# A change to a kernel

A Trainium2 kernel in raw Bass. Each change is traced through the code before it is run; then its result is given, and at the end why.

## The inputs

From the reference program:

~~~python
kernel_name = 'mk_vit_tower_cls_d2_tok_img768_r4_c0331a'
~~~

The reference program's inputs, by name, type and shape:

~~~text
x: float32 [4, 3, 64, 64]
cls_tok: float32 [1, 1, 192]
L0_tok_W0: float32 [64, 48]
L0_tok_b0: float32 [64]
L0_tok_W1: float32 [64, 192]
L0_tok_b1: float32 [64]
L0_tok_W2: float32 [64, 768]
L0_tok_b2: float32 [64]
L0_tok_Wf: float32 [192, 192]
L0_tok_bf: float32 [192]
L0_tok_idx0: int32 [4096]
L0_tok_idx1: int32 [1024]
L0_tok_idx2: int32 [256]
L0_attn_sc_token: float32 [1, 196, 192]
L0_attn_W_qkv: float32 [192, 576]
L0_attn_W_proj: float32 [192, 192]
L0_attn_b_proj: float32 [192]
L0_ffn_phi: float32 [192, 32, 32]
L0_ffn_scale: float32 [1]
L0_ffn_w1: float32 [32, 192, 768]
L0_ffn_b1: float32 [32, 768]
L0_ffn_w2: float32 [32, 768, 192]
L0_ffn_b2: float32 [32, 192]
L1_attn_w_in: float32 [576, 192]
L1_attn_b_in: float32 [576]
L1_attn_w_sf: float32 [576, 3]
L1_attn_b_sf: float32 [576]
L1_attn_h: float32 [48, 512]
L1_attn_norm_w: float32 [192]
L1_attn_w_out: float32 [192, 192]
L1_attn_b_out: float32 [192]
L1_ffn_router_w: float32 [192, 8]
L1_ffn_wi: float32 [8, 192, 768]
L1_ffn_wo: float32 [8, 768, 192]
~~~

## The kernel

This version passes the check below. Parts that the changes do not touch are left out, as marked.

~~~python
from contextlib import ExitStack
import concourse.bass as bass
from concourse import mybir
STAGES = 5
P = 128
B = 4
D = 192
DC = 2
DK = D // DC
NP_ = 256
JT = NP_ // P
TAIL = B * JT
NT = TAIL + 1
L = NP_ + 1
QUAD = 32
LN_EPS = 1e-5
F32 = mybir.dt.float32
# ... lines 18 to 22 left out
ds = bass.ds
def bc(ap, axis, n):
    v = ap.unsqueeze(axis)
    return v.broadcast_to([*v.shape[:axis], n, *v.shape[axis + 1:]])
class Core:
    def __init__(self, nc, ctx):
        self.nc, self.ctx = nc, ctx
        self.in_stage, self.stage_sems = False, []
        self.ps = ctx.enter_context(nc.psum_tensor("banks", [P, 8, 512], F32))
        self.ident = self.sb("ident", [P, P])
        self.h = self.sb("h", [P, NT, D])
        self.xn = self.sb("xn", [P, NT, D])
        self.xt = self.sb("xt", [DK, DC, NT * P])
        self.stats = self.sb("stats", [P, NT, 6])
        self.mv = self.sb("mv", [P, NT, 2])
        self.veps = self.sb("veps", [P, NT])
        self.half = self.sb("half", [P, NT])
# ... lines 40 to 45 stand in the diff
        return (ctx or self.ctx).enter_context(self.nc.sbuf_tensor(name, shape, dt))
    def sem(self, name):
        s = self.nc.alloc_semaphore(name=name)
# ... lines 49 to 54 stand in the diff
        self.stats = k.sem(f"{tag}_norm_stats")
        self.moments = k.sem(f"{tag}_norm_moments")
        self.veps = k.sem(f"{tag}_norm_veps")
        self.rstd = k.sem(f"{tag}_norm_rstd")
        self.normed = k.sem(f"{tag}_norm_normed")
        self.turned = k.sem(f"{tag}_norm_turned")
        self.xt_ready = k.sem(f"{tag}_norm_xt_ready")
    def vector(self, dve):
# ... lines 63 to 69 left out
        dve.tensor_scalar(k.veps[:, :], k.mv[:, :, 1], LN_EPS, None, ALU.add).then_inc(self.veps, 1)
# ... lines 71 to 78 left out
    def tensor(self, pe, src_ready=None):
        k = self.k
        src_ready = src_ready or self.normed
        for t in range(NT):
            pe.wait_ge(src_ready, t + 1)
            for c in range(DC):
                at = (t % 2) * 2 * P + c * P
                mm = pe.transpose(k.ps[0:DK, t // 2, at:at + P], k.xn[:, t, c * DK:(c + 1) * DK],
                                  k.ident[:, :])
            mm.then_inc(self.turned, 1)
    def scalar(self, act):
        k = self.k
        for g in range((NT + 1) // 2):
            n = min(2, NT - 2 * g)
            act.wait_ge(self.turned, 2 * g + n)
            act.activation(
                k.xt[:, :, 2 * g * P:(2 * g + n) * P].rearrange("p c (t q) -> p t c q", t=n),
                k.ps[0:DK, g, 0:2 * n * P].rearrange("p (t c q) -> p t c q", t=n, c=DC),
                ACT.Copy).then_inc(self.xt_ready, 1)
NORM_BANKS = (NT + 1) // 2
E_TOK = 64
G_TOK = 16
FEAT = (3, 12, 48)
# ... lines 102 to 107 stand in the diff
        idx0 = sb("idx0", [P, 32], I32)
        idx1 = sb("idx1", [P, 8], I32)
        idx2 = sb("idx2", [P, 2], I32)
        g0 = sb("g0", [P, 2, G_TOK, B * 3])
        g1 = sb("g1", [P, 8, B * 12])
        g2 = sb("g2", [P, 2, B * 48])
        g0b = sb("g0b", [P, 2, B, G_TOK * 3])
        g1b = sb("g1b", [P, B, 8 * 12])
        w0 = sb("w0", [48, E_TOK])
        w1 = sb("w1", [96, 2, E_TOK])
# ... lines 118 to 148 stand in the diff
                sp.dma_start(idx2[:, :], a["idx2"]).then_inc(idx_in, 16)
                sp.dma_start(idx1[:, :], a["idx1"]).then_inc(idx_in, 16)
                sp.dma_start(idx0[:, :], a["idx0"]).then_inc(idx_in, 16)
                sp.dma_start(k.ident[:, :], a["ident"]).then_inc(k.s_ident, 16)
                phi.load(sp)
                sp.dma_start(w2[:, :, :], a["tw2"]).then_inc(w_in, 16)
                sp.dma_start(w1[:, :, :], a["tw1"]).then_inc(w_in, 16)
# ... lines 156 to 165 stand in the diff
                for dst, src, loaded in k.preload:
                    sp.dma_start(dst, src).then_inc(loaded, 16)
                sp.wait_ge(cls_in, 16 * B)
            @block.gpsimd
            def _(pool):
# ... lines 171 to 211 stand in the diff
                pe.wait_ge(phi.ss_r, 1)
                for b in range(B):
                    mm = pe.transpose(ps[0:96, 5, b * P:(b + 1) * P],
                                      g1b[:, b, :], k.ident[:, :])
                mm.then_inc(tr1, 1)
                pe.wait_ge(xt1, 1)
                for c in range(2):
                    mm = pe.matmul(ps[0:E_TOK, 2, 256:512].rearrange("p (b t) -> p b t", b=B),
# ... lines 220 to 303 stand in the diff
        @block.sync
        def _(sp):
            for b in range(B):
                sp.dma_start(out[b, 1:L, :].rearrange("(j p) d -> p j d", p=P),
                             k.h[:, JT * b:JT * (b + 1), :]).then_inc(stored, 16)
                sp.dma_start(out[b, 0:1, :], k.h[QUAD * b:QUAD * b + 1, TAIL, :]).then_inc(stored, 16)
            sp.wait_ge(stored, 16 * 2 * B)
HEADS = 12
DH = D // HEADS
# ... lines 313 to 338 left out
def stage_attn(k, a):
    nc, ps = k.nc, k.ps
    with ExitStack() as st:
        def sb(name, shape, dt=F32):
            return k.sb(name, shape, dt, st)
# ... lines 344 to 351 left out
        nm = sb("nm", [P, 2, JT, P])
        qa = sb("qa", [P, 2, NP_])
        pt = sb("pt", [P, 4, 2, 2, L])
        oc = sb("oc", [P, 2, L])
        rinv = sb("rinv", [P, 2, JT, HG4])
        rwide = sb("rwide", [P, 2, JT, P])
        ot = sb("ot", [P, 2, HC, NP_])
# ... lines 359 to 370 left out
        scored_t, exped, cls_in, pv = (k.sem(f"attn_{n}") for n in ("scores_t", "exp", "cls_columns", "pv"))
# ... lines 372 to 376 left out
        with nc.Block() as block:
            @block.gpsimd
            def _(pool):
# ... lines 380 to 389 left out
                for n in range(CHUNKS):
                    b, c = n // HC, n % HC
                    for i in range(4):
# ... lines 393 to 399 left out
                        pool.tensor_copy(pt[0:kr, s % 4, :, :, NP_],
                                         pct[0:kr, t:t + 2, at:at + 2].rearrange("p t g -> p g t")
                                         ).then_inc(cls_in, 1)
# ... lines 403 to 405 left out
                    pool.tensor_copy(clso[:, b, c:c + 1], oc[:, n % 2, NP_:L]).then_inc(clso_r, 1)
                widen(CHUNKS - 1)
            @block.tensor
            def _(pe):
# ... lines 410 to 493 left out
                def values(n, i):
                    b, c, s = n // HC, n % HC, 4 * n + i
                    pe.wait_ge(exped, s + 1)
                    pe.wait_ge(cls_in, s + 1)
# ... lines 498 to 518 left out
                def spread(n):
                    pe.wait_ge(rwide_r, n + 1)
                    for j in range(JT):
                        mm = pe.matmul(ps[:, 7, NP_ + j * P:NP_ + (j + 1) * P], rwide[:, n % 2, j, :],
                                       k.ident[:, :], start=True, stop=True)
                    mm.then_inc(rinv_b, 1)
# ... lines 525 to 572 left out
            def _(act):
                act.wait_ge(k.s_attn_w, 16 * N_ATTN_W)
                act.wait_ge(v3_m, 1)
                for c in range(HC):
                    act.wait_ge(ksc_m, c + 1)
                    act.activation(kt[:, c, :, L:NK], bc(ps[:, 5 + c, 0:SC], 1, B), ACT.Identity,
                                   bias=k.one_row[:, 0:1]).then_inc(ksc_r, 1)
                act.wait_ge(ones_r, 1)
                act.activation(vt[0:99, 3 * B, :].rearrange("p (h v) -> p h v", v=VW)[:, :, 0:DH],
                               ps[0:99, 5, 256:256 + D].rearrange("p (h v) -> p h v", v=DH),
                               ACT.Copy).then_inc(v3_r, 1)
                for g in range(B):
                    act.wait_ge(norm.turned, 2 * g + 2)
                    act.activation(xq[:, :, g, 0:NP_].rearrange("p c (t q) -> p t c q", t=JT),
                                   ps[0:DK, g, :].rearrange("p (t c q) -> p t c q", t=JT, c=DC),
                                   ACT.Copy).then_inc(xq_r, 1)
                act.wait_ge(norm.turned, NT)
                cls = ps[0:DK, B, 0:2 * P].rearrange("p (c q) -> p c q", c=DC)[:, :, 0:P:QUAD]
                act.activation(xq[:, :, :, NP_], cls, ACT.Copy).then_inc(xq_r, 1)
                act.activation(k.x2[:, :, :, 0], cls, ACT.Copy).then_inc(x2_r, 1)
                for b in range(B):
                    for c in range(HC):
                        act.wait_ge(q_m, b * HC + c + 1)
                        act.activation(qt[:, c, b, :], ps[:, c, 0:L], ACT.Copy,
                                       scale=DH ** -0.5).then_inc(q_r, 1)
                    act.wait_ge(v_m, b + 1)
                    act.activation(
                        vt[:, 3 * b:3 * b + 2, :].rearrange("p t (h v) -> p t h v", v=VW)[:, :, :, 0:DH],
                        ps[:, 6, 0:JT * D].rearrange("p (t h v) -> p t h v", t=JT, v=DH),
                        ACT.Copy).then_inc(v_r, 1)
                act.wait_ge(nmc_r, 1)
                act.activation(pcr[:, :], ps[:, 6, 0:NK], ACT.Exp, bias=nmc[:, 0:1]).then_inc(pcr_r, 1)
                act.wait_ge(pct_m, 1)
                act.activation(pct[:, 0:2, :], ps[:, 7, 0:2 * P].rearrange("p (t q) -> p t q", t=2),
                               ACT.Copy).then_inc(pct_r, 1)
                act.activation(pct[0:99, 2:4, :], ps[0:99, 7, 2 * P:4 * P].rearrange("p (t q) -> p t q", t=2),
                               ACT.Copy).then_inc(pct_r, 1)
                for n in range(CHUNKS):
# ... lines 611 to 623 left out
                    act.activation(oc[:, n % 2, :], ps[:, 6, 0:L], ACT.Copy).then_inc(oc_r, 1)
            @block.vector
            def _(dve):
# ... lines 627 to 630 left out
                for b in range(B):
                    for c in range(HC):
                        dve.wait_ge(k_m, b * HC + c + 1)
                        dve.tensor_scalar(kt[:, c, b, 0:L], ps[:, 3 + c, 0:L], k.one_row[:, 0:1], None,
                                          ALU.add).then_inc(k_r, 1)
# ... lines 636 to 640 left out
                dve.tensor_tensor(qc[:, :, :, :], bc(k.head_mask[:, :, :], 2, B),
                                  bc(qt[:, :, :, NP_], 3, QUAD), ALU.mult).then_inc(qc_r, 1)
# ... lines 643 to 650 left out
                def less_max(n):
                    dve.wait_ge(mrow, n + 1)
                    dve.tensor_tensor(qa[:, n % 2, :], qt[:, n % HC, n // HC, 0:NP_], ps[:, 7, 0:NP_],
                                      ALU.add).then_inc(qa_r, 1)
# ... lines 655 to 659 left out
                for n in range(CHUNKS + 1):
                    for i in range(4):
# ... lines 662 to 668 left out
                        if i == 2 and n >= 1:
                            m = n - 1
                            dve.wait_ge(rinv_b, m + 1)
                            dve.tensor_tensor(ot[:, m // HC % 2, m % HC, :], oc[:, m % 2, 0:NP_],
                                              ps[:, 7, NP_:2 * NP_], ALU.mult).then_inc(ot_r, 1)
                        if i == 3 and n >= 1 and n % HC == 0:
# ... lines 675 to 677 left out
                            dve.tensor_tensor(hh, hh, ps[:, 7, 0:JT * D].rearrange("p (j d) -> p j d", j=JT),
                                              ALU.add).then_inc(h_r, 1)
# ... lines 680 to 687 left out
                dve.tensor_tensor(k.h[:, TAIL, :], k.h[:, TAIL, :], ps[:, 5, 0:D],
                                  ALU.add).then_inc(h_r, 1)
def layout_attn(i):
# ... lines 691 to 706 left out
    return {
# ... lines 708 to 711 left out
        "one_row": (row % QUAD == DH).astype(np.float32).reshape(P, 1),
# ... lines 713 to 718 left out
R = P // SL
EC = EX // R
L2_TINY = 1e-24
def alloc_soft(k, a, st):
    k.phi = k.sb("phi", [DK, DC, ES], F32, st)
# ... lines 724 to 727 left out
    k.scale = k.sb("soft_scale", [P, 1], F32, st)
# ... lines 729 to 735 left out
class Phi:
    def __init__(self, k, a, sb):
# ... lines 738 to 744 left out
        self.wide = sb("phi_factor", [DK, ES])
        self.sq_r, self.ss_m, self.ss_r, self.ssm_r, self.rn_r, self.rs_r, self.diag_r, self.wide_m, self.wide_r = (
            k.sem(f"phi_{n}") for n in ("squares", "ss", "ss_copied", "ss_max", "rnorm", "rnorm_scaled",
                                        "diag", "spread", "factor"))
    def load(self, sp):
        k = self.k
        sp.dma_start(k.phi[:, :, :], self.a["phi"]).then_inc(k.s_phi, 16)
        sp.dma_start(k.scale[:, :], self.a["sscale"].broadcast_to([P, 1])).then_inc(k.s_phi, 16)
    def squares(self, act):
        act.wait_ge(self.k.s_phi, 32)
        for d in range(DC):
            act.activation(self.sq[:, d, :], self.k.phi[:, d, :], ACT.Square).then_inc(self.sq_r, 1)
    def column_sums(self, pe, bank):
        k = self.k
        pe.wait_ge(k.s_ones, 1)
        pe.wait_ge(self.sq_r, DC)
        for e in range(EC):
            for d in range(DC):
                mm = pe.matmul(k.ps[:, bank, e:e + 1], self.sq[:, d, e * P:(e + 1) * P], k.ones[0:DK, 0:1],
                               start=d == 0, stop=d == DC - 1)
        mm.then_inc(self.ss_m, 1)
    def copy_sums(self, act, bank):
        act.wait_ge(self.ss_m, 1)
        act.activation(self.ss[:, :], self.k.ps[:, bank, 0:EC], ACT.Copy).then_inc(self.ss_r, 1)
# ... lines 769 to 775 left out
    def diagonals(self, act):
        k = self.k
        act.wait_ge(self.rn_r, 1)
        act.activation(self.rs[:, :], self.rn[:, :], ACT.Copy, scale=k.scale[:, 0:1]).then_inc(self.rs_r, 1)
        act.wait_ge(self.rs_r, 1)
        act.wait_ge(k.s_ident, 16)
        for e in range(EC):
            act.activation(self.diag[:, e, :], k.ident[:, :], ACT.Copy, scale=self.rs[:, e:e + 1]
                           ).then_inc(self.diag_r, 1)
    def spread(self, pe, bank):
        k = self.k
        pe.wait_ge(self.diag_r, EC)
        for c in range(2):
            mm = pe.matmul(k.ps[0:DK, bank + c, :], k.ones[:, 0:DK],
                           self.diag[:, 4 * c:4 * c + 4, :].rearrange("p e q -> p (e q)"), start=True, stop=True)
        mm.then_inc(self.wide_m, 1)
    def copy_factor(self, act, bank):
        act.wait_ge(self.wide_m, 1)
# ... lines 794 to 804 stand in the diff
    with ExitStack() as st:
        slots = k.sb("slots", [DK, DC, EX, B * SL], F32, st)
        cwt = k.sb("combine_t", [P, EC, NT * P], F32, st)
        cst = k.sb("expert_share_t", [EX, NT * P], F32, st)
        soft_dispatch(k, a, slots, cwt, cst)
        soft_experts(k, a, slots, cwt, cst)
def soft_dispatch(k, a, slots, cwt, cst):
    nc, ps = k.nc, k.ps
    ORDER = [TAIL, *range(TAIL)]
# ... lines 814 to 816 left out
    with ExitStack() as st:
        def sb(name, shape, dt=F32):
            return k.sb(name, shape, dt, st)
# ... lines 820 to 846 left out
        with nc.Block() as block:
            @block.sync
            def _(sp):
# ... lines 850 to 853 left out
                sp.dma_start(dwb[:, :, :], bass.AP(tensor=cls_rows.tensor, offset=0,
# ... lines 855 to 857 left out
            def _(pool):
# ... lines 859 to 870 left out
            def _(pe):
                def turn_x(n):
                    t, bank = ORDER[n], 4 + n % 4
# ... lines 874 to 876 left out
                    for c in range(DC):
                        at = c * P
                        mm = pe.transpose(ps[0:DK, bank, at:at + P], k.xn[:, t, c * DK:(c + 1) * DK], k.ident[:, :])
                    mm.then_inc(turned, 1)
                def logits(n):
# ... lines 882 to 885 left out
                    for c in range(2):
                        for d in range(DC):
                            mm = pe.matmul(ps[:, 2 * (n % 2) + c, :], k.xt[:, d, t * P:(t + 1) * P],
                                           k.phi[:, d, c * 512:(c + 1) * 512], start=d == 0, stop=d == DC - 1)
# ... lines 890 to 938 left out
            def _(act):
                def copy_xt(n):
                    t, bank = ORDER[n], 4 + n % 4
                    act.wait_ge(turned, n + 1)
                    act.activation(k.xt[:, :, t * P:(t + 1) * P],
                                   ps[0:DK, bank, 0:2 * P].rearrange("p (c q) -> p c q", c=DC),
                                   ACT.Copy).then_inc(xt_r, 1)
                def exps(n):
# ... lines 947 to 950 left out
                    act.activation(f0[:, t, :], me[:, t, :], ACT.Exp, bias=ngm[:, t:t + 1]).then_inc(f0_r, 1)
                def factors(n):
                    t = ORDER[n]
                    act.wait_ge(zi_r, n + 1)
                    act.activation(f0[:, t, :], f0[:, t, :], ACT.Copy, scale=zi[:, t:t + 1]).then_inc(f_r, 1)
                    act.activation(fs[:, t, :], fs[:, t, :], ACT.Copy, scale=zi[:, t:t + 1]).then_inc(cs_r, 1)
                def copy_cwt(n):
                    t = ORDER[n]
                    act.wait_ge(cw_t, n + 1)
                    for c in range(2):
                        act.activation(cwt[:, 4 * c:4 * c + 4, t * P:(t + 1) * P],
                                       ps[:, 4 + c, :].rearrange("p (e q) -> p e q", e=4),
                                       ACT.Copy).then_inc(cwt_r, 1)
# ... lines 964 to 974 left out
                for c in range(3):
                    w = min(512, NT * P - c * 512)
                    act.activation(cst[:, c * 512:c * 512 + w], ps[0:EX, c, 0:w],
                                   ACT.Copy).then_inc(cst_r, 1)
            @block.vector
            def _(dve):
# ... lines 981 to 986 left out
                dve.tensor_scalar(vmin[:, :], k.mv[:, :, 1], L2_TINY, L2_TINY * LN_EPS, ALU.mult,
                                  ALU.add).then_inc(vmin_r, 1)
# ... lines 989 to 1007 left out
                def weights(n):
# ... lines 1009 to 1011 left out
                    dve.tensor_reduce(se[:, t, :], e3, AXX, ALU.add).then_inc(se_r, 1)
# ... lines 1013 to 1025 left out
                def copy_slots(m):
# ... lines 1027 to 1031 left out
                    dve.scalar_tensor_tensor(
# ... lines 1033 to 1036 left out
                        ALU.mult, ALU.add).then_inc(sl_r, 1)
# ... lines 1038 to 1045 left out
def soft_experts(k, a, slots, cwt, cst):
    nc, ps = k.nc, k.ps
    with ExitStack() as st:
# ... lines 1049 to 1054 left out
        with nc.Block() as block:
            @block.sync
            def _(sp):
# ... lines 1058 to 1063 left out
            def _(pe):
# ... lines 1065 to 1105 left out
            def _(act):
                with act.Fori(0, EC) as i:
                    for r in range(R):
                        for j in range(HJ):
                            if j % 3 == 0:
                                act.wait_ge(l1, (i * R + r) * 2 + j // 3 + 1)
                            ins = act.activation(
                                hid[:, r % 2, j, :],
                                ps[:, 2 * (r % 2) + j // 3, (j % 3) * P:(j % 3 + 1) * P], ACT.Gelu,
                                bias=k.b1[:, ds(i * R + r, 1), j])
# ... lines 1116 to 1118 left out
            def _(dve):
# ... lines 1120 to 1127 left out
                for g in range(TAIL // 2):
                    dve.wait_ge(comb, 2 * g + 2)
                    hh = k.h[:, 2 * g:2 * g + 2, :].rearrange("p t d -> p (t d)")
                    dve.tensor_tensor(hh, hh, ps[:, g, 0:2 * D], ALU.add).then_inc(added, 1)
                for b in range(B):
                    dve.wait_ge(comb_c, b + 1)
                    hh = k.h[QUAD * b:QUAD * b + 1, TAIL, :]
                    dve.tensor_tensor(hh, hh, ps[QUAD * b:QUAD * b + 1, 4, 0:D],
                                      ALU.add).then_inc(added, 1)
# ... lines 1137 to 1149 left out
NG = NH // HG
# ... lines 1151 to 1159 left out
        def sb(name, shape):
            return k.sb(f"hy_{name}", shape, F32, st)
# ... lines 1162 to 1185 left out
def hyena_inputs(k, a, x):
    nc, ps = k.nc, k.ps
    with ExitStack() as st:
        def sb(name, shape, dt=F32):
            return k.sb(name, shape, dt, st)
# ... lines 1191 to 1199 left out
        w_in, pad, um, ur, c0, c1, c2, tm, xr, cls_m, cls_r = (
# ... lines 1201 to 1203 left out
        with nc.Block() as block:
            @block.sync
            def _(sp):
                for dst, n in ((win[:, :, :], "hwin"), (bin_[:, :], "hbin"), (wsf[:, :, :], "hwsf"),
                               (bsf[:, :], "hbsf"), (pick[:, :, :, :], "hpick")):
                    sp.dma_start(dst, a[n]).then_inc(w_in, 16)
# ... lines 1210 to 1222 left out
            def _(pool):
# ... lines 1224 to 1226 left out
            def _(pe):
                norm.tensor(pe)
                pe.wait_ge(w_in, 80)
# ... lines 1230 to 1275 left out
            def _(act):
                norm.scalar(act)
                act.wait_ge(pad, 1)
                def bias(q):
                    if q >= 2:
                        act.wait_ge(c2, q - 1)
                    for c in range(3):
# ... lines 1283 to 1287 left out
                        act.activation(dst, src, ACT.Identity, bias=bin_[:, q:q + 1]).then_inc(ur, 1)
                def turned(q):
# ... lines 1290 to 1292 left out
                    for j in range(JT):
                        act.activation(
                            dst[:, j, (q % 2) * 384:(q % 2 + 1) * 384].rearrange(order, b=B, i=CH),
                            ps[:, 6 + j, 0:384].rearrange("p (b n i) -> p b n i", b=B, i=CH),
                            ACT.Copy).then_inc(xr, 1)
# ... lines 1298 to 1305 left out
                act.activation(x.x1c[:, :], ps[:, 5, P:P + CH * B], ACT.Copy).then_inc(cls_r, 1)
# ... lines 1307 to 1310 left out
                act.activation(x.vc[:, :], ps[:, 5, P:P + CH * B], ACT.Copy).then_inc(cls_r, 1)
            @block.vector
            def _(dve):
                norm.vector(dve)
                dve.wait_ge(w_in, 80)
                dve.wait_ge(pad, 1)
                for q in range(UC):
                    dve.wait_ge(ur, 3 * q + 3)
                    o = uc[:, q - 2, :, :] if q >= 2 else u0[:, q, :, :]
                    dve.tensor_scalar(o, u[:, q % 2, :, 0:L], wsf[:, q, 0:1], bsf[:, q:q + 1],
                                      ALU.mult, ALU.add).then_inc(c0, 1)
                    dve.wait_ge(c0, q + 1)
                    dve.scalar_tensor_tensor(o, u[:, q % 2, :, 1:1 + L], wsf[:, q, 1:2], o, ALU.mult,
                                             ALU.add).then_inc(c1, 1)
# ... lines 1325 to 1327 left out
def hyena_mix(k, a, x):
    nc, ps = k.nc, k.ps
# ... lines 1330 to 1333 left out
    with ExitStack() as st:
        def sb(name, shape, dt=F32):
            return k.sb(name, shape, dt, st)
# ... lines 1337 to 1351 left out
        w_in, zeroed, kv_r, conv, gated, kvc_r, kvz_r = (
# ... lines 1353 to 1357 left out
        with nc.Block() as block:
            @block.sync
            def _(sp):
# ... lines 1361 to 1371 left out
            def _(pool):
# ... lines 1373 to 1386 left out
                for g in range(NG):
# ... lines 1388 to 1391 left out
                    if g == 1:
                        pool.wait_ge(w_in, 80)
                        pool.tensor_tensor(k.h[:, :, :], k.h[:, :, :], bc(bout[:, :], 1, NT),
                                           ALU.add).then_inc(h0, 1)
                        pool.wait_ge(h0, 1)
                        pool.tensor_tensor(k.h[:, :, :], k.h[:, :, :], k.xn[:, :, :], ALU.add).then_inc(h1, 1)
# ... lines 1398 to 1400 left out
            def _(pe):
# ... lines 1402 to 1408 left out
                def convolve(m):
                    g, r = m // GP_, m // GP_ % 2
                    if m % GP_ == 0:
                        pe.wait_ge(x.band_in[r], 16 * (g // 2 + 1))
                        pe.wait_ge(kv_r, JT * (g + 1))
# ... lines 1414 to 1442 left out
                pe.wait_ge(w_in, 80)
# ... lines 1444 to 1482 left out
            def _(act):
                act.wait_ge(w_in, 80)
# ... lines 1485 to 1490 left out
            def _(dve):
# ... lines 1492 to 1504 left out
                dve.tensor_scalar(mse[:, :], ps[:, MS, 0:NT], 1.0 / D, RMS_EPS, ALU.mult, ALU.add).then_inc(mse_r, 2)
# ... lines 1506 to 1510 left out
                def add(tile, col, src):
                    dve.scalar_tensor_tensor(k.h[:, tile, :], src, rms[:, col:col + 1], k.h[:, tile, :],
                                             ALU.mult, ALU.add).then_inc(h2, 1)
# ... lines 1514 to 1523 left out
def layout_hyena(i):
# ... lines 1525 to 1545 left out
    spread = (lambda w: np.tile(w.reshape(NG, QUAD, -1).transpose(1, 0, 2), (B, 1, 1)))
# ... lines 1547 to 1572 left out
def stage_switch(k, a):
    nc, ps = k.nc, k.ps
    with ExitStack() as st:
        def sb(name, shape, dt=F32):
            return k.sb(name, shape, dt, st)
        rw = sb("router_w", [DK, DC, SE])
        tri = sb("before", [P, P])
# ... lines 1580 to 1585 left out
        zeros = sb("zeros", [P, D])
# ... lines 1587 to 1627 left out
        with nc.Block() as block:
            @block.sync
            def _(sp):
# ... lines 1631 to 1633 left out
                for t in range(ST + 1):
                    sp.dma_start(k.sorted_x[t * P:(t + 1) * P, :], zeros[:, :]).then_inc(cleared, 16)
                sp.dma_start(k.sorted_y[ST * P:(ST + 1) * P, :], zeros[:, :]).then_inc(cleared, 16)
# ... lines 1637 to 1644 left out
            def _(pool):
                pool.memset(zeros[:, :], 0.0).then_inc(zero, 1)
# ... lines 1647 to 1664 left out
            def _(pe):
# ... lines 1666 to 1736 left out
            def _(act):
# ... lines 1738 to 1740 left out
                def xt_copy(t):
                    act.wait_ge(xt_m, t + 1)
                    act.activation(xst[:, :, :].rearrange("p c q -> p (c q)"), ps[0:DK, 0, 0:DC * P],
                                   ACT.Copy).then_inc(xt_r, 1)
# ... lines 1745 to 1747 left out
                def ht_copy(t):
                    act.wait_ge(ht_m, t + 1)
                    act.activation(hst[:, 0:3, :].rearrange("p j q -> p (j q)"), ps[:, 3, 0:HH],
                                   ACT.Copy).then_inc(ht_a, 1)
# ... lines 1752 to 1759 left out
            def _(dve):
# ... lines 1761 to 1795 left out
                dve.tensor_tensor(desti[:, :], dest[:, :], spare[:, :], ALU.add).then_inc(dest_r, 1)
# ... lines 1797 to 1827 left out
                for t in range(NT):
                    dve.wait_ge(gathered, 16 * NT)
                    dve.scalar_tensor_tensor(k.h[:, t, :], yg[:, t, :], top[:, t:t + 1], k.h[:, t, :],
                                             ALU.mult, ALU.add).then_inc(added, 1)
def layout_switch(i):
    import numpy as np
    one = np.ones
    valid = one((P, NT), np.float32)
    valid[:, TAIL] = 0
    valid[QUAD * np.arange(B), TAIL] = 1
    spare = np.where(valid > 0, 0, ST * P + np.arange(P)[:, None]).astype(np.float32)
    e = np.arange(SE)
    f = np.float32
# ... lines 1841 to 1880 left out
def upsample(n_in, n_out):
    import numpy as np
    pos = (np.arange(n_out, dtype=np.float32) + np.float32(0.5)) * np.float32(n_in / n_out) - np.float32(0.5)
    pos = np.clip(pos, 0.0, n_in - 1).astype(np.float32)
    i0 = np.floor(pos).astype(np.int32)
    w = (pos - i0).astype(np.float32)
    m = np.zeros((n_in, n_out), np.float32)
    np.add.at(m, (i0, np.arange(n_out)), np.float32(1) - w)
    np.add.at(m, (np.minimum(i0 + 1, n_in - 1), np.arange(n_out)), w)
    return m
def layout(i):
    import numpy as np
    x = i["x"]
    o = {
        "x0": x.transpose(2, 3, 0, 1).reshape(4096, 12),
        "x1": x.reshape(4, 3, 32, 2, 32, 2).transpose(2, 4, 0, 3, 5, 1).reshape(1024, 48),
        "x2": x.reshape(4, 3, 16, 4, 16, 4).transpose(2, 4, 0, 3, 5, 1).reshape(256, 192),
        "idx0": i["L0_tok_idx0"].reshape(2, 128, 16).transpose(1, 0, 2).reshape(128, 32),
        "idx1": i["L0_tok_idx1"].reshape(64, 2, 8).transpose(1, 0, 2).reshape(128, 8),
        "idx2": i["L0_tok_idx2"].reshape(16, 2, 8).transpose(2, 0, 1).reshape(128, 2),
        "tw0": i["L0_tok_W0"].T,
        "tw1": i["L0_tok_W1"].T.reshape(2, 96, 64).transpose(1, 0, 2),
        "tw2": i["L0_tok_W2"].T.reshape(16, 48, 64).transpose(1, 0, 2),
        "tb": np.stack([i["L0_tok_b0"], i["L0_tok_b1"], i["L0_tok_b2"]], 1),
        "twf": i["L0_tok_Wf"].T.reshape(3, 64, 192).transpose(1, 0, 2),
# ... lines 1906 to 1913 stand in the diff
    return {n: np.ascontiguousarray(v) for n, v in o.items()}
def kernel(**inputs):
    import numpy as np
    import concourse.bacc as bacc
    from concourse.bass_utils import run_bass_kernel_spmd
# ... lines 1919 to 1926 left out
~~~

## The check

Each version is built for the chip and then run in the instruction-level simulator with its race detector on. The run must end, and the outputs must be finite and agree with the reference within bounds. A version can fail by a data race, a semaphore race, a deadlock, NaN or inf, wrong values, a read of memory that it has not written, or a refusal by the build. The simulator fills memory that was never written with NaN and refuses most reads of bytes that still belong to an earlier tile.

## Change 1, to the kernel above

~~~diff
--- before.py
+++ after.py
@@ -40,6 +40,8 @@
         self.rs = self.sb("rs", [P, NT])
         self.ones = self.sb("ones", [P, P])
         self.s_half, self.s_ones = self.sem("half_ready"), self.sem("ones_ready")
+        self.dense = self.sb("dense", [P, 512], BF16)
+        self.s_dense = self.sem("dense_ready")
         self.preload = []
         self.s_ident = self.sem("ident_loaded")
     def sb(self, name, shape, dt=F32, ctx=None):
@@ -49,6 +51,9 @@
         if self.in_stage:
             self.stage_sems.append(s)
         return s
+def keep_busy(k, pe, bank, n):
+    for _ in range(n):
+        pe.matmul(k.ps[:, bank, :], k.dense[:, 0:P], k.dense[:, :], start=True, stop=True)
 class Norm:
     def __init__(self, k, tag):
         self.k = k
@@ -102,6 +107,7 @@
 ROWS = (4096, 1024, 256)
 def stage_tok(k, a):
     nc, ps = k.nc, k.ps
+    PAIRS_ = B // 2
     with ExitStack() as st:
         def sb(name, shape, dt=F32):
             return k.sb(name, shape, dt, st)
@@ -118,31 +124,35 @@
         w2 = sb("w2", [48, G_TOK, E_TOK])
         tb = sb("tb", [E_TOK, 3])
         wf = sb("wf", [E_TOK, 3, D])
-        up1 = sb("up1", [E_TOK + 1, NP_])
-        up2 = sb("up2", [16, NP_])
-        x0t = sb("x0t", [48, B * NP_])
+        up = sb("up", [P, NP_])
+        x0t = sb("x0t", [48, JT, B * P])
         x1t = sb("x1t", [96, B, 2, 64])
         x2t = sb("x2t", [48, 2, B, P])
-        y0t = sb("y0t", [E_TOK, B * NP_])
+        y0t = sb("y0t", [E_TOK, JT, B * P])
         y1t = sb("y1t", [E_TOK, B * 64])
         y2t = sb("y2t", [E_TOK, B * 16])
-        z1 = sb("z1", [E_TOK + 1, B, D])
-        z2 = sb("z2", [16, B, D])
+        z = sb("tok_z", [P, B, D])
         phi = Phi(k, a, sb)
         idx_in = k.sem("tok_idx_loaded")
         w_in = k.sem("tok_weights_loaded")
-        cls_zero = k.sem("tok_cls_rows_zero")
-        cls_in = k.sem("tok_cls_loaded")
-        got = [k.sem(f"tok_gathered{i}") for i in range(3)]
-        got0 = [got[0], k.sem("tok_gathered0b")]
+        cls_zero, z_zero = k.sem("tok_cls_rows_zero"), k.sem("tok_z_zero")
+        cls_in, bf_in = k.sem("tok_cls_loaded"), k.sem("tok_bias_row_loaded")
+        got2, got1, got0a, got0b = (k.sem(f"tok_gathered{n}") for n in ("2", "1", "0a", "0b"))
         by1, by0 = k.sem("tok_by_image1"), k.sem("tok_by_image0")
         tr2, tr1, tr0 = (k.sem(f"tok_turned{i}") for i in (2, 1, 0))
-        xt2, xt1, xt0 = (k.sem(f"tok_xt{i}") for i in (2, 1, 0))
+        xt2, xt1 = (k.sem(f"tok_xt{i}") for i in (2, 1))
+        xt0a, xt0v = k.sem("tok_xt0_scalar"), k.sem("tok_xt0_vector")
         ym2, ym1, ym0 = (k.sem(f"tok_y{i}") for i in (2, 1, 0))
-        yr2, yr1, yr0 = (k.sem(f"tok_yt{i}") for i in (2, 1, 0))
-        yr0 = [yr0, k.sem("tok_yt0b")]
+        yr2, yr1 = (k.sem(f"tok_yt{i}") for i in (2, 1))
+        yr0a, yr0v = k.sem("tok_yt0_scalar"), k.sem("tok_yt0_vector")
         zm2, zm1, zr2, zr1 = (k.sem(f"tok_{n}") for n in ("z2", "z1", "z2_copied", "z1_copied"))
         hm, hr = k.sem("tok_h"), k.sem("tok_h_copied")
+        def h_bank(j, p):
+            return (3, 4, 6, 7)[2 * j + p]
+        def turn_bank(j, p):
+            return 1 if (j, p) == (1, 1) else 0
+        def embed_bank(j, p):
+            return 5 if (j, p) == (1, 0) else 2
         with nc.Block() as block:
             @block.sync
             def _(sp):
@@ -156,10 +166,10 @@
                 sp.dma_start(w0[:, :], a["tw0"]).then_inc(w_in, 16)
                 sp.dma_start(tb[:, :], a["tb"]).then_inc(w_in, 16)
                 sp.dma_start(wf[:, :, :], a["twf"]).then_inc(w_in, 16)
-                sp.dma_start(up1[:, :], a["up1"]).then_inc(w_in, 16)
-                sp.dma_start(up2[:, :], a["up2"]).then_inc(w_in, 16)
+                sp.dma_start(up[:, :], a["up"]).then_inc(w_in, 16)
+                sp.wait_ge(z_zero, 1)
                 for b in range(B):
-                    sp.dma_start(z1[E_TOK:E_TOK + 1, b, :], a["tbf"]).then_inc(w_in, 16)
+                    sp.dma_start(z[E_TOK:E_TOK + 1, b, :], a["tbf"]).then_inc(bf_in, 16)
                 sp.wait_ge(cls_zero, 1)
                 for b in range(B):
                     sp.dma_start(k.h[QUAD * b:QUAD * b + 1, TAIL, :], a["cls"]).then_inc(cls_in, 16)
@@ -171,41 +181,60 @@
                 pool.memset(k.h[:, TAIL, :], 0.0).then_inc(cls_zero, 1)
                 pool.memset(k.half[:, :], -0.5).then_inc(k.s_half, 1)
                 pool.memset(k.ones[:, :], 1.0).then_inc(k.s_ones, 1)
+                pool.memset(k.dense[:, :], 1.0).then_inc(k.s_dense, 1)
                 pool.wait_ge(idx_in, 48)
                 for j in range(2):
                     pool.indirect_dma_start(g2[:, j, :], None, a["x2"],
                                             bass.IndirectOffsetOnAxis(ap=idx2[:, j:j + 1], axis=0)
-                                            ).then_inc(got[2], 16)
+                                            ).then_inc(got2, 16)
                 for j in range(8):
                     pool.indirect_dma_start(g1[:, j, :], None, a["x1"],
                                             bass.IndirectOffsetOnAxis(ap=idx1[:, j:j + 1], axis=0)
-                                            ).then_inc(got[1], 16)
+                                            ).then_inc(got1, 16)
+                for j in range(G_TOK):
+                    pool.indirect_dma_start(g0[:, 0, j, :], None, a["x0"],
+                                            bass.IndirectOffsetOnAxis(ap=idx0[:, j:j + 1], axis=0)
+                                            ).then_inc(got0a, 16)
                 phi.rnorms(pool)
-                for j in range(32):
-                    pool.indirect_dma_start(g0[:, j // G_TOK, j % G_TOK, :], None, a["x0"],
-                                            bass.IndirectOffsetOnAxis(ap=idx0[:, j:j + 1], axis=0)
-                                            ).then_inc(got0[j // G_TOK], 16)
+                for j in range(G_TOK):
+                    pool.indirect_dma_start(g0[:, 1, j, :], None, a["x0"],
+                                            bass.IndirectOffsetOnAxis(ap=idx0[:, G_TOK + j:G_TOK + j + 1], axis=0)
+                                            ).then_inc(got0b, 16)
+                phi.scale(pool)
             @block.tensor
             def _(pe):
+                def turn0(j, pairs):
+                    for p in pairs:
+                        for b in (2 * p, 2 * p + 1):
+                            mm = pe.transpose(ps[0:48, turn_bank(j, p), b * P:(b + 1) * P], g0b[:, j, b, :], k.ident[:, :])
+                        mm.then_inc(tr0, 1)
+                def embed0(j, p):
+                    pe.matmul(ps[0:E_TOK, embed_bank(j, p), p * 2 * P:(p + 1) * 2 * P], w0[:, :],
+                              x0t[:, j, p * 2 * P:(p + 1) * 2 * P], start=True, stop=True).then_inc(ym0, 1)
+                def add0(j, p):
+                    for q in range(2):
+                        b = 2 * p + q
+                        mm = pe.matmul(ps[:, h_bank(j, p), q * D:(q + 1) * D], y0t[:, j, b * P:(b + 1) * P],
+                                       wf[:, 0, :], start=False, stop=q == 1)
+                    mm.then_inc(hm, 1)
                 pe.wait_ge(k.s_ident, 16)
                 phi.column_sums(pe, 5)
-                pe.wait_ge(got[2], 32)
+                pe.wait_ge(got2, 32)
                 for j in range(2):
                     for b in range(B):
                         mm = pe.transpose(ps[0:48, j, b * P:(b + 1) * P],
                                           g2[:, j, b * 48:(b + 1) * 48], k.ident[:, :])
                     mm.then_inc(tr2, 1)
-                pe.wait_ge(w_in, 16 * (7 + B))
+                pe.wait_ge(w_in, 16 * 6)
                 pe.wait_ge(xt2, 2)
                 for g in range(G_TOK):
                     mm = pe.matmul(ps[0:E_TOK, 2, 0:64].rearrange("p (b t) -> p b t", b=B),
                                    w2[:, g, :], x2t[:, g // 8, :, (g % 8) * 16:(g % 8 + 1) * 16],
                                    start=g == 0, stop=g == G_TOK - 1)
                 mm.then_inc(ym2, 1)
-                phi.spread(pe, 6)
                 pe.wait_ge(yr2, 1)
                 for b in range(B):
-                    mm = pe.matmul(ps[0:16, 3 + b // 2, (b % 2) * D:(b % 2 + 1) * D],
+                    mm = pe.matmul(ps[96:112, 3 + b // 2, (b % 2) * D:(b % 2 + 1) * D],
                                    y2t[:, b * 16:(b + 1) * 16], wf[:, 2, :], start=True, stop=True)
                 mm.then_inc(zm2, 1)
                 pe.wait_ge(by1, 1)
@@ -220,84 +249,105 @@
                                    w1[:, c, :], x1t[:, :, c, :], start=c == 0, stop=c == 1)
                 mm.then_inc(ym1, 1)
                 pe.wait_ge(yr1, 1)
-                pe.wait_ge(phi.wide_r, 2)
                 for b in range(B):
                     mm = pe.matmul(ps[0:64, 6 + b // 2, (b % 2) * D:(b % 2 + 1) * D],
                                    y1t[:, b * 64:(b + 1) * 64], wf[:, 1, :], start=True, stop=True)
                 mm.then_inc(zm1, 1)
-                for i in range(2):
-                    pe.wait_ge(by0, i + 1)
-                    for b in range(B):
-                        mm = pe.transpose(ps[0:48, i, b * P:(b + 1) * P],
-                                          g0b[:, i, b, :], k.ident[:, :])
-                    mm.then_inc(tr0, 1)
-                pe.wait_ge(xt0, 2)
-                for i in range(2):
-                    pe.matmul(ps[0:E_TOK, 2 if i == 0 else 5, :], w0[:, :],
-                              x0t[:, i * 512:(i + 1) * 512], start=True, stop=True).then_inc(ym0, 1)
                 pe.wait_ge(zr2, 2)
                 pe.wait_ge(zr1, 2)
-                for t in range(TAIL):
-                    b, j = t // JT, t % JT
-                    out = ps[:, (3, 4, 6, 7)[b], j * D:(j + 1) * D]
-                    pe.wait_ge(yr0[b // 2], 1)
-                    pe.matmul(out, y0t[:, t * P:(t + 1) * P], wf[:, 0, :], start=True, stop=False)
-                    pe.matmul(out, up1[:, j * P:(j + 1) * P], z1[:, b, :], start=False, stop=False)
-                    pe.matmul(out, up2[:, j * P:(j + 1) * P], z2[:, b, :], start=False,
-                              stop=True).then_inc(hm, 1)
+                pe.wait_ge(bf_in, 16 * B)
+                phi.spread(pe, 0)
+                for j in range(JT):
+                    for p in range(PAIRS_):
+                        pe.matmul(ps[:, h_bank(j, p), 0:2 * D], up[:, j * P:(j + 1) * P],
+                                  z[:, 2 * p:2 * p + 2, :].rearrange("q b d -> q (b d)"), start=True, stop=False)
+                pe.wait_ge(by0, 1)
+                pe.wait_ge(phi.wide_r, 2)
+                turn0(0, range(PAIRS_))
+                pe.wait_ge(xt0a, 1)
+                for p in range(PAIRS_):
+                    embed0(0, p)
+                pe.wait_ge(yr0a, 1)
+                for p in range(PAIRS_):
+                    add0(0, p)
+                pe.wait_ge(k.s_dense, 1)
+                keep_busy(k, pe, 0, FILL_TOK)
+                pe.wait_ge(by0, 2)
+                turn0(1, range(PAIRS_))
+                pe.wait_ge(xt0a, 2)
+                embed0(1, 0)
+                pe.wait_ge(xt0v, 1)
+                embed0(1, 1)
+                pe.wait_ge(yr0a, 2)
+                add0(1, 0)
+                pe.wait_ge(yr0v, 1)
+                add0(1, 1)
             @block.scalar
             def _(act):
+                def copy_h(j, p):
+                    act.wait_ge(hm, 2 * j + p + 1)
+                    act.activation(k.h[:, 2 * p * JT + j:(2 * p + 1) * JT + j + 1:JT, :],
+                                   ps[:, h_bank(j, p), 0:2 * D].rearrange("q (b d) -> q b d", b=2),
+                                   ACT.Copy).then_inc(hr, 1)
                 phi.squares(act)
                 phi.copy_sums(act, 5)
                 for i in range(2):
                     act.wait_ge(tr2, i + 1)
                     act.activation(x2t[:, i, :, :].rearrange("p b q -> p (b q)"), ps[0:48, i, :],
                                    ACT.Copy).then_inc(xt2, 1)
-                phi.diagonals(act)
-                phi.copy_factor(act, 6)
+                act.wait_ge(w_in, 16 * 6)
+                act.wait_ge(ym2, 1)
+                act.activation(y2t[:, :], ps[0:E_TOK, 2, 0:64], ACT.Identity, bias=tb[:, 2:3]).then_inc(yr2, 1)
+                act.wait_ge(got1, 128)
+                act.activation(g1b[:, :, :].rearrange("p b (j f) -> p b j f", j=8),
+                               g1[:, :, :].rearrange("p j (b f) -> p b j f", b=B), ACT.Copy).then_inc(by1, 1)
+                act.wait_ge(z_zero, 1)
                 act.wait_ge(zm2, 1)
                 for i in range(2):
-                    act.activation(z2[:, 2 * i:2 * i + 2, :].rearrange("p b d -> p (b d)"),
-                                   ps[0:16, 3 + i, 0:2 * D], ACT.Copy).then_inc(zr2, 1)
+                    act.activation(z[96:112, 2 * i:2 * i + 2, :].rearrange("p b d -> p (b d)"),
+                                   ps[96:112, 3 + i, 0:2 * D], ACT.Copy).then_inc(zr2, 1)
+                act.wait_ge(tr1, 1)
+                act.activation(x1t[:, :, :, :].rearrange("p b a t -> p (b a t)"), ps[0:96, 5, :],
+                               ACT.Copy).then_inc(xt1, 1)
+                act.wait_ge(ym1, 1)
+                act.activation(y1t[:, :], ps[0:E_TOK, 2, 256:512], ACT.Identity, bias=tb[:, 1:2]).then_inc(yr1, 1)
                 act.wait_ge(zm1, 1)
                 for i in range(2):
-                    act.activation(z1[0:64, 2 * i:2 * i + 2, :].rearrange("p b d -> p (b d)"),
+                    act.activation(z[0:64, 2 * i:2 * i + 2, :].rearrange("p b d -> p (b d)"),
                                    ps[0:64, 6 + i, 0:2 * D], ACT.Copy).then_inc(zr1, 1)
+                act.wait_ge(got0a, 16 * G_TOK)
+                act.activation(g0b[:, 0, :, :].rearrange("p b (g c) -> p b g c", c=3),
+                               g0[:, 0, :, :].rearrange("p g (b c) -> p b g c", b=B), ACT.Copy).then_inc(by0, 1)
+                phi.diagonals(act)
+                phi.copy_factor(act, 0)
+                act.wait_ge(tr0, 2)
+                act.activation(x0t[:, 0, :], ps[0:48, 0, :], ACT.Copy).then_inc(xt0a, 1)
                 act.wait_ge(ym0, 2)
-                act.activation(y0t[:, 512:1024], ps[0:E_TOK, 5, :], ACT.Identity,
-                               bias=tb[:, 0:1]).then_inc(yr0[1], 1)
+                act.activation(y0t[:, 0, :], ps[0:E_TOK, 2, :], ACT.Identity, bias=tb[:, 0:1]).then_inc(yr0a, 1)
+                for p in range(PAIRS_):
+                    copy_h(0, p)
+                act.wait_ge(tr0, 3)
+                act.activation(x0t[:, 1, 0:2 * P], ps[0:48, turn_bank(1, 0), 0:2 * P], ACT.Copy).then_inc(xt0a, 1)
+                act.wait_ge(ym0, 3)
+                act.activation(y0t[:, 1, 0:2 * P], ps[0:E_TOK, embed_bank(1, 0), 0:2 * P], ACT.Identity,
+                               bias=tb[:, 0:1]).then_inc(yr0a, 1)
+                copy_h(1, 0)
             @block.vector
             def _(dve):
-                dve.wait_ge(ym2, 1)
-                dve.tensor_scalar(y2t[:, :], ps[0:E_TOK, 2, 0:64], tb[:, 2:3], None,
-                                  ALU.add).then_inc(yr2, 1)
-                dve.wait_ge(got[1], 128)
-                dve.tensor_copy(g1b[:, :, :].rearrange("p b (j f) -> p b j f", j=8),
-                                g1[:, :, :].rearrange("p j (b f) -> p b j f", b=B)).then_inc(by1, 1)
-                dve.wait_ge(tr1, 1)
-                dve.tensor_copy(x1t[:, :, :, :].rearrange("p b a t -> p (b a t)"),
-                                ps[0:96, 5, :]).then_inc(xt1, 1)
-                dve.wait_ge(ym1, 1)
-                dve.tensor_scalar(y1t[:, :], ps[0:E_TOK, 2, 256:512], tb[:, 1:2], None,
-                                  ALU.add).then_inc(yr1, 1)
-                for i in range(2):
-                    dve.wait_ge(got0[i], 256)
-                    dve.tensor_copy(g0b[:, i, :, :].rearrange("p b (g c) -> p b g c", c=3),
-                                    g0[:, i, :, :].rearrange("p g (b c) -> p b g c", b=B)
-                                    ).then_inc(by0, 1)
-                for i in range(2):
-                    dve.wait_ge(tr0, i + 1)
-                    dve.tensor_copy(
-                        x0t[:, :].rearrange("p (b j q) -> p b j q", b=B, j=2)[:, :, i, :],
-                        ps[0:48, i, :].rearrange("p (b q) -> p b q", b=B)).then_inc(xt0, 1)
-                dve.wait_ge(ym0, 1)
-                dve.tensor_scalar(y0t[:, 0:512], ps[0:E_TOK, 2, :], tb[:, 0:1], None,
-                                  ALU.add).then_inc(yr0[0], 1)
-                for b in range(B):
-                    dve.wait_ge(hm, JT * (b + 1))
-                    dve.tensor_copy(k.h[:, JT * b:JT * b + JT, :].rearrange("p t d -> p (t d)"),
-                                    ps[:, (3, 4, 6, 7)[b], 0:JT * D]).then_inc(hr, 1)
-                phi.scale(dve)
+                dve.memset(z[:, :, :], 0.0).then_inc(z_zero, 1)
+                dve.wait_ge(w_in, 16 * 6)
+                dve.wait_ge(got0b, 16 * G_TOK)
+                dve.tensor_copy(g0b[:, 1, :, :].rearrange("p b (g c) -> p b g c", c=3),
+                                g0[:, 1, :, :].rearrange("p g (b c) -> p b g c", b=B)).then_inc(by0, 1)
+                dve.wait_ge(tr0, 4)
+                dve.tensor_copy(x0t[:, 1, 2 * P:4 * P], ps[0:48, turn_bank(1, 1), 2 * P:4 * P]).then_inc(xt0v, 1)
+                dve.wait_ge(ym0, 4)
+                dve.tensor_scalar(y0t[:, 1, 2 * P:4 * P], ps[0:E_TOK, embed_bank(1, 1), 2 * P:4 * P], tb[:, 0:1], None,
+                                  ALU.add).then_inc(yr0v, 1)
+                dve.wait_ge(hm, 4)
+                dve.tensor_copy(k.h[:, 2 * JT + 1:3 * JT + 2:JT, :],
+                                ps[:, h_bank(1, 1), 0:2 * D].rearrange("q (b d) -> q b d", b=2)).then_inc(hr, 1)
+FILL_TOK = 64
 def store(k, out):
     stored = k.sem("out_stored")
     with k.nc.Block() as block:
@@ -794,11 +844,11 @@
         for c in range(2):
             act.activation(self.wide[:, c * 512:(c + 1) * 512], self.k.ps[0:DK, bank + c, :],
                            ACT.Copy).then_inc(self.wide_r, 1)
-    def scale(self, dve):
-        dve.wait_ge(self.wide_r, 2)
-        dve.wait_ge(self.sq_r, DC)
+    def scale(self, pool):
+        pool.wait_ge(self.wide_r, 2)
+        pool.wait_ge(self.sq_r, DC)
         for d in range(DC):
-            dve.tensor_tensor(self.k.phi[:, d, :], self.k.phi[:, d, :], self.wide[:, :],
+            pool.tensor_tensor(self.k.phi[:, d, :], self.k.phi[:, d, :], self.wide[:, :],
                               ALU.mult).then_inc(self.k.s_phi_unit, 1)
 def stage_soft(k, a):
     nc, ps = k.nc, k.ps
@@ -1906,8 +1956,8 @@
         "tbf": i["L0_tok_bf"].reshape(1, 192),
         "cls": i["cls_tok"].reshape(1, 192),
         "ident": np.eye(128, dtype=np.float32),
-        "up1": np.concatenate([upsample(64, 256), np.ones((1, 256), np.float32)]),
-        "up2": upsample(16, 256),
+        "up": np.concatenate([upsample(64, 256), np.ones((1, 256), np.float32), np.zeros((31, 256), np.float32),
+                              upsample(16, 256), np.zeros((16, 256), np.float32)]),
     }
     for f in (layout_attn, layout_soft, layout_hyena, layout_switch):
         o.update(f(i))
~~~

### Trace

1. Hunks in order.
- Core: `dense` [P,512] BF16 and `s_dense`.
- `keep_busy`: n matmuls of `dense` into one bank.
- `stage_tok` buffers: `up` and `z` replace `up1`, `up2`, `z1`, `z2`; `x0t` and `y0t` are regrouped as [.., JT, B*P]; semaphores are renamed or split; bank functions are added.
- sync: `up` load, a `z_zero` wait, `bf_in`.
- gpsimd: dense memset, gathers split into `got0a`/`got0b`, `phi.rnorms` between them, `phi.scale` at the end.
- tensor: z2 rows at PSUM 96:112, spread in banks 0 and 1, one z matmul per (j,p), level 0 in halves, 64 fillers.
- scalar and vector: most copies go to scalar; the second half is shared.
- `Phi.scale` takes pool; the layout builds `up`.

2. Weight counts. The loads that increment `w_in` are w2, w1, w0, tb, wf and up: six, so 96. PE, ACT and DVE all wait for `16 * 6`. The four bias rows go to `bf_in`, and PE waits for 64. These are full totals, so they close.

3. `z`. Who writes every byte before PE reads all 128 partitions? `dve.memset(z[:, :, :], 0.0)` increments `z_zero`. sync waits on it before writing row 64, and ACT before writing 96:112, with 0:64 later on the same engine. PE waits `zr2` 2, `zr1` 2 and `bf_in` 64. The rows of `up` are 64 + 1 + 31 + 16 + 16 = 128, which puts the weights on rows 0:64, 64 and 96:112. The remaining rows are zero times zero. No NaN enters.

4. Is output 96:112 legal? M is 16 and the start is 96, one of the column starts the Trainium skill names for tiles (0/32/64/96). The lhsT and rhs start at partition 0 with K = 64. ACT reads and writes 96:112 on the same partitions. It is legal.

5. PSUM groups. `h_bank` gives 3, 4, 6, 7. The z matmul starts columns 0:384 of each bank with `start=True`; then `add0` adds columns 0:192 and 192:384 with `start=False`. No other start touches those banks in between, so the written bits stay set and the sums add. The earlier readers of banks 3 and 4 (`zr2`) and 6 and 7 (`zr1`) are awaited.

6. Banks 0, 1, 2, 5. Spread writes 0 and 1 after `xt2` 2 was awaited. PE waits `wide_r` 2 before `turn0(0)` writes bank 0. ACT reads it after `tr0` 2, and PE waits `xt0a` 1 before the fillers write bank 0. `turn0(1)` uses bank 0, then bank 1, and its readers wait `tr0` 3 and 4. `embed0(0,·)` fills bank 2 in two halves, read after `ym0` 2. `embed0(1,0)` uses bank 5, whose reader gave `xt1`; `embed0(1,1)` uses bank 2 after `yr0a` 1. At `ym0` 3 ACT reads bank 5 while PE may write bank 2. For `hm` 1, 2, 3, 4 the banks are 3, 4, 6, 7, each read after its own count. No bank conflict appears.

7. Indices. `copy_h(0,0)` writes tiles 0:3:2, that is 0 and 2; `copy_h(0,1)` writes 4 and 6; `copy_h(1,0)` writes 1 and 3; DVE writes 5:8:2, that is 5 and 7. All eight tiles are covered. Transpose columns b*P match the `y0t` slices.

8. Deadlock. ACT's sequence is by1, zr2, xt1, yr1, zr1, by0, diagonals, factor. PE's is zm2, wait by1, tr1, ym1, zm1, wait zr1, spread, wait by0. Diagonals need `rn_r` from pool, which issues rnorms after the `got0a` gathers; `ss_r` for it came early. Pool's `phi.scale` waits `wide_r` 2 after all gathers are issued. No cycle.

9. `phi.scale` on pool reads only SBUF, and `wide_r` 2 and `sq_r` DC order it after the writes and the squares reads. `dense` is awaited by `s_dense`. Its 1 KiB stays live in all stages, and those totals cannot be formed from what is printed. The definition of `BF16` would lie in lines 18 to 22, left out.

10. Which semaphores now have two incrementing engines? `hr` gets three from ACT and one from DVE, with no printed wait. `by0` gets one from ACT (`g0b[:, 0, ...]` after `got0a` 256) and one from DVE (`g0b[:, 1, ...]` after `got0b` 256). PE does `pe.wait_ge(by0, 1)` and takes it to mean half 0. Does anything order the DVE increment after the ACT one? DVE waits only `z_zero`'s own memset in program order, `w_in` and `got0b`. Pool issues `got0b` after the `got0a` gathers and rnorms; none of that waits for ACT's `by0`. ACT must first pass `ym2`, `zm2`, `tr1`, `ym1`, `zm1`. DVE can therefore raise `by0` to 1 while ACT is still earlier in its list. A value of 1 does not identify the half.

11. Does another edge save it? PE runs `phi.spread(pe, 0)` before the wait, and spread waits `diag_r` EC, which ACT raises after its `by0` instruction. The Trainium skill calls ScalarE's queue strict FIFO. So half 0 is likely really written when PE arrives, and wrong data in `g0b[:, 0]` is not expected. The two increments on `by0` are still unordered with each other, and the wait for 1 can be met by either. The neighbouring pairs `xt0a`/`xt0v` and `yr0a`/`yr0v` are split by engine, while this pair is not.

12. Step 3 called ACT's later write ordered by program order; its wait on `z_zero` precedes both writes, so that holds. The `by0` wait for 2 needs both increments and is unambiguous.

13. Weighing. Values, banks, counts and `z` all close. The one open place is `by0`: two engines increment it with nothing between them, and a wait stands at the intermediate value 1. The `diag_r` path may excuse it, since it makes the data safe, so a pass stays quite possible. A detector that asks whether different increments can meet the wait would report it. The forecast is a semaphore race on `by0`, with moderate confidence.

Verdict before the run: it fails with a semaphore race (chance of passing: 43 in 100).

### Result

The version passed the check.

## Why change 1 passed

A near version failed with a data race:

~~~text
PsumBankConflict: PSUM bank conflict (core 0): Activation READ(banks) and the earlier PE WRITE(banks) both use PSUM bank 1, partitions 0-31, and nothing orders them: the earlier instruction is PE instruction #138 and engine Activation is only synchronized with PE instructions through #136.
Prior Instruction I-399 :  PE Matmult out=[dt.float32@banks_set+896:[[4096, 48], [1, 128]]] in=[dt.float32@ident_set:[[128, 128], [1, 128]], dt.float32@g0b_set+336:[[384, 128], [1, 48]]] start_tensor_calc=True stop_tensor_calc=True is_transpose=True tile_size=(128, 64) tile_position=(0, 0)  update:S[tok_turned0]++1
[cut]
~~~

From that version to this one:

~~~diff
--- before.py
+++ after.py
@@ -150,4 +150,8 @@
         def h_bank(j, p):
             return (3, 4, 6, 7)[2 * j + p]
+        def turn_bank(j, p):
+            return 1 if (j, p) == (1, 1) else 0
+        def embed_bank(j, p):
+            return 5 if (j, p) == (1, 0) else 2
         with nc.Block() as block:
             @block.sync
@@ -203,8 +207,8 @@
                     for p in pairs:
                         for b in (2 * p, 2 * p + 1):
-                            mm = pe.transpose(ps[0:48, j, b * P:(b + 1) * P], g0b[:, j, b, :], k.ident[:, :])
+                            mm = pe.transpose(ps[0:48, turn_bank(j, p), b * P:(b + 1) * P], g0b[:, j, b, :], k.ident[:, :])
                         mm.then_inc(tr0, 1)
                 def embed0(j, p):
-                    pe.matmul(ps[0:E_TOK, (2, 5)[j], p * 2 * P:(p + 1) * 2 * P], w0[:, :],
+                    pe.matmul(ps[0:E_TOK, embed_bank(j, p), p * 2 * P:(p + 1) * 2 * P], w0[:, :],
                               x0t[:, j, p * 2 * P:(p + 1) * 2 * P], start=True, stop=True).then_inc(ym0, 1)
                 def add0(j, p):
@@ -324,7 +328,7 @@
                     copy_h(0, p)
                 act.wait_ge(tr0, 3)
-                act.activation(x0t[:, 1, 0:2 * P], ps[0:48, 1, 0:2 * P], ACT.Copy).then_inc(xt0a, 1)
+                act.activation(x0t[:, 1, 0:2 * P], ps[0:48, turn_bank(1, 0), 0:2 * P], ACT.Copy).then_inc(xt0a, 1)
                 act.wait_ge(ym0, 3)
-                act.activation(y0t[:, 1, 0:2 * P], ps[0:E_TOK, 5, 0:2 * P], ACT.Identity,
+                act.activation(y0t[:, 1, 0:2 * P], ps[0:E_TOK, embed_bank(1, 0), 0:2 * P], ACT.Identity,
                                bias=tb[:, 0:1]).then_inc(yr0a, 1)
                 copy_h(1, 0)
@@ -337,7 +341,7 @@
                                 g0[:, 1, :, :].rearrange("p g (b c) -> p b g c", b=B)).then_inc(by0, 1)
                 dve.wait_ge(tr0, 4)
-                dve.tensor_copy(x0t[:, 1, 2 * P:4 * P], ps[0:48, 1, 2 * P:4 * P]).then_inc(xt0v, 1)
+                dve.tensor_copy(x0t[:, 1, 2 * P:4 * P], ps[0:48, turn_bank(1, 1), 2 * P:4 * P]).then_inc(xt0v, 1)
                 dve.wait_ge(ym0, 4)
-                dve.tensor_scalar(y0t[:, 1, 2 * P:4 * P], ps[0:E_TOK, 5, 2 * P:4 * P], tb[:, 0:1], None,
+                dve.tensor_scalar(y0t[:, 1, 2 * P:4 * P], ps[0:E_TOK, embed_bank(1, 1), 2 * P:4 * P], tb[:, 0:1], None,
                                   ALU.add).then_inc(yr0v, 1)
                 dve.wait_ge(hm, 4)
~~~

The riskiest place is the second half of level 0, where PE fills pair 1 while ACT already drains pair 0. ACT passes `act.wait_ge(tr0, 3)` and reads pair 0; PE may still be transposing pair 1. `return 1 if (j, p) == (1, 1) else 0` puts pair 0 in bank 0 and pair 1 in bank 1.

The near version used bank `j`, so both pairs sat in bank 1. Its message fits exactly: `banks_set+896` is 512 + 384, bank 1 with b = 3, and `g0b_set+336` is 192 + 144, j = 1 with b = 3. That transpose is PE #138; ACT was synchronized only through #136. The read is likely the `x0t[:, 1, 0:2 * P]` copy, which the message does not name. Columns differ, but the Trainium skill's PSUM page says two engines collide by bank and quadrant, not address.

`return 5 if (j, p) == (1, 0) else 2` does the same for the next stage: ACT reads bank 5 after `ym0` 3 while PE writes bank 2. Had both pairs stayed in bank 5, a conflict there would be likely (not run). Reuse is covered too: `wide_r` 2 frees bank 1, `xt0a` 1 bank 0, `yr0a` 1 bank 2 and `xt1` bank 5.

On a chip. No chip run of this version is shown, and a pass in the simulator leaves that open.

The trace in hindsight. Step 13 is where the forecast went wrong. Step 11 had already found the closing edge: `phi.spread(pe, 0)` stands before `pe.wait_ge(by0, 1)`, spread waits `pe.wait_ge(self.diag_r, EC)`, and ACT raises `diag_r` in `phi.diagonals(act)`, after its `by0` copy. So when PE reaches the wait, half 0 is complete whether or not DVE has also incremented. Step 13 granted that this path "makes the data safe", yet forecast that the two unordered incrementers would be reported anyway. The printed order of spread and the wait answered it; the run reported nothing there.

Step 6 gave the right banks but ran the overlap by hand only for banks 5 and 2. It never set ACT's read at `tr0` 3 against PE's pair 1, the place the near version broke. Step 8 also stated what pool's rnorms need and give, though that body is not printed. The recounts of weights, `up` rows and tile indices hold.

To carry over. When a stage is split so one engine drains the first part while PE writes the next, check that the parts lie in different PSUM banks or in different quadrants of one bank, since disjoint columns do not help. When two engines increment a semaphore with an intermediate wait, look for another wait already passed that guarantees the needed increment before calling it a race.
